# A change to a kernel

A Trainium2 kernel in raw Bass. Each change is traced through the code before it is run; then its result is given, and at the end why.

## The inputs

From the reference program:

~~~python
kernel_name = 'mk_adaln_d2_jaxref_r8_57b593'
~~~

The reference program's inputs, by name, type and shape:

~~~text
L0_attn_hidden_states: float32 [4, 256, 256]
L0_attn_W_qkvz: float32 [256, 12288]
L0_attn_W_ba: float32 [256, 64]
L0_attn_conv_w: float32 [8192, 4]
L0_attn_dt_bias: float32 [32]
L0_attn_A_log: float32 [32]
L0_attn_norm_weight: float32 [128]
L0_attn_W_out: float32 [4096, 256]
L0_ffn_wq_gate: int32 [704, 256]
L0_ffn_s_gate: float32 [704]
L0_ffn_wq_up: int32 [704, 256]
L0_ffn_s_up: float32 [704]
L0_ffn_wq_down: int32 [256, 704]
L0_ffn_s_down: float32 [256]
L0_c: float32 [4, 256]
L0_wmod: float32 [256, 1536]
L1_attn_wq: float32 [256, 256]
L1_attn_wk: float32 [256, 256]
L1_attn_wv: float32 [256, 256]
L1_attn_wo: float32 [256, 256]
L1_ffn_factors: float32 [8, 256, 256]
L1_ffn_bias: float32 [256]
L1_c: float32 [4, 256]
L1_wmod: float32 [256, 1536]
~~~

## The kernel

This version passes the check below. Parts that the changes do not touch are left out, as marked.

~~~python
import concourse.bass as bass
from concourse import mybir
from contextlib import ExitStack
import numpy as np
F32 = mybir.dt.float32
BF16 = mybir.dt.bfloat16
F32R = mybir.dt.float32r
I32 = mybir.dt.int32
ALU = mybir.AluOpType
ACT = mybir.ActivationFunctionType
AX = mybir.AxisListType
B, T, D = 4, 256, 256
P = 128
NC = T // P
NT = B * NC
KC = D // P
NKH, R = 16, 2
NVH = NKH * R
# ... lines 19 to 21 left out
BLK = 32
NBLK = P // BLK
HALF = P // 2
SLOTS = NC * NBLK * B * R
# ... lines 26 to 30 left out
MODS = 6
def build(nc, x_d, wqkvz_d, wba_d, convw_d, dtb_d, alog_d, nw_d, wout_d, wg_d, sg_d, wu_d, su_d, wd_d, sd_d,
# ... lines 33 to 35 left out
    def sem(name):
        if name not in sems:
            sems[name] = outer.enter_context(nc.semaphore(name))
        return sems[name]
    def wait(eng, name, value):
        if isinstance(value, int) and value <= 0:
            return
        eng.wait_ge(sem(name), value)
    class Chain:
        def __init__(self, eng, name):
            self.eng, self.name, self.n = eng, name, 0
        def after(self, ins):
            ins.then_inc(sem(self.name), 1)
            self.n += 1
            self.eng.wait_ge(sem(self.name), self.n)
    with outer:
        def sb(name, shape, dt=F32, ctx=outer):
# ... lines 53 to 59 stand in the diff
        x = sb("x", [P, NT, D])
        xn = sb("xn", [P, NT, D])
        hT = sb("hT", [P, KC, B * T])
        eye = sb("eye", [P, T])
        modT = sb("modT", [P, 2, MODS * KC, B])
# ... lines 65 to 69 left out
        ident = eye[:, 0:P]
        def ln_vector(dve, i, ready):
            for b in range(B + 1):
# ... lines 73 to 79 left out
                if b > 0:
                    dve.wait_ge(sem("ln_rstd"), 2 * (i * B + b))
                    for t in range(NC * (b - 1), NC * b):
                        nc.vector.tensor_scalar(xn[:, t, :], x[:, t, :], mv[:, t, 0:1], rstd[:, t:t + 1],
                                                ALU.subtract, ALU.mult).then_inc(sem("ln_norm"), 1)
        def ln_pool(pool, i):
            for b in range(B):
                ts = slice(NC * b, NC * (b + 1))
                pool.wait_ge(sem("ln_mv"), i * NT + NC * (b + 1))
                nc.gpsimd.tensor_scalar(vare[:, ts], mv[:, ts, 1], 1e-5, None, ALU.add).then_inc(sem("ln_rstd"), 1)
                pool.wait_ge(sem("ln_rstd"), 2 * (i * B + b) + 1)
                nc.gpsimd.tensor_tensor(rstd[:, ts], vare[:, ts], mhalf[:, ts], ALU.pow).then_inc(sem("ln_rstd"), 1)
        def ln_turn(pe, i, b, banks=(0, 1)):
# ... lines 93 to 95 left out
            for k in range(KC):
                for c in range(NC):
                    last = nc.tensor.transpose(bank[banks[b % 2]][:, k * T + c * P:k * T + (c + 1) * P],
                                               xn[:, NC * b + c, k * P:(k + 1) * P], ident)
# ... lines 100 to 103 left out
        def ln_place(act, i, b, layer, shift, scale, banks=(0, 1)):
            act.wait_ge(sem("ln_tr"), i * B + b + 1)
            for k in range(KC):
                nc.scalar.activation(hT[:, k, b * T:(b + 1) * T], bank[banks[b % 2]][:, k * T:(k + 1) * T],
                                     ACT.Identity, bias=modT[:, layer, shift * KC + k, b:b + 1],
                                     scale=modT[:, layer, scale * KC + k, b:b + 1]).then_inc(sem("ln_hT"), 1)
        def ln_scalar(act, i, layer, shift, scale):
            for b in range(B):
                ln_place(act, i, b, layer, shift, scale)
        beta = sb("beta", [P, NT, NVH])
# ... lines 114 to 116 left out
        with ExitStack() as s1:
# ... lines 118 to 123 left out
            wo = [sb(f"wo{p}", [P, R, D], ctx=s1) for p in range(2)]
# ... lines 125 to 146 left out
            Tt = sb("Tt", [SLOTS, BLK, BLK], ctx=s1)
            tmp = sb("tmp", [SLOTS, 256], ctx=s1)
            U = sb("U", [P, B, NC * R, HALF], ctx=s1)
            UT = sb("UT", [P, B, NC * R, P], ctx=s1)
            A1 = sb("A1", [P, 2 * NC * R, BLK], ctx=s1)
            A2 = sb("A2", [P, 2 * NC * R, HALF], ctx=s1)
# ... lines 153 to 159 left out
            OTs = sb("OTs", [P, R, NC, P], ctx=s1)
            craw = sb("craw", [B, 2, D], ctx=s1)
            csil = sb("csil", [P, 2, KC, B], ctx=s1)
            wba = sb("wba", [P, KC, NVH * 2], ctx=s1)
            dtb = sb("dtb", [P, NVH], ctx=s1)
            alog = sb("alog", [P, NVH], ctx=s1)
            ea = sb("ea", [P, NVH], ctx=s1)
# ... lines 167 to 176 stand in the diff
            def at(kh, b, per, k=0):
                return kh * (B * per) + (b * per + k)
            LEAD_QK, LEAD_GRAM, LEAD_VZ = 2 * B, 2 * B - 1, 3
# ... lines 180 to 186 left out
            def pe_qk(kh, p, b, t):
# ... lines 188 to 191 left out
                for k in range(KC):
                    for n, (w, h) in enumerate(PARTS):
# ... lines 194 to 212 left out
            def pe_v(kh, p, b, t):
# ... lines 214 to 218 left out
                for k in range(KC):
                    for n, (w, h) in enumerate(PARTS):
# ... lines 221 to 224 left out
            def pe_z(kh, p, b, c):
                if c == 0:
                    wait(nc.tensor, "conv_v", at(kh, b, 6, 6))
                for k in range(KC):
                    for n, (w, h) in enumerate(PARTS):
# ... lines 230 to 233 left out
            def pe_vt(kh, p, b, turned):
# ... lines 235 to 237 left out
                for c in range(NC):
                    for h in range(R):
                        n = c * R + h
                        last = nc.tensor.transpose(bVT[:, n * P:(n + 1) * P], sv[b % 2][:, h, c * P:(c + 1) * P], ident)
# ... lines 242 to 246 left out
            def pe_merge(kh, p, g, stage):
# ... lines 248 to 256 left out
                for i in range(2):
                    b = 2 * g + i
                    for m in range(NC * R):
# ... lines 260 to 262 left out
                        o32, o64 = slice(s * BLK, (s + 1) * BLK), slice(s * HALF, (s + 1) * HALF)
                        l1 = slice(256 + s * BLK, 256 + (s + 1) * BLK)
                        if stage == 0:
                            nc.tensor.matmul(bU[32:64, o32], low[0:32, 32:64], U[0:32, b, m, 0:32], start=True, stop=True)
# ... lines 267 to 276 left out
            def pe_solve(kh, p, b, n):
                half = bX[:, n % 2 * 256:n % 2 * 256 + 256]
# ... lines 279 to 413 left out
            def act_y(kh, p, b, c):
# ... lines 415 to 418 left out
                nc.scalar.activation(Y[:, c], bX[:, n % 2 * 256:n % 2 * 256 + 256].rearrange("p (h d) -> p h d", h=R),
                                     ACT.Copy).then_inc(sem("y"), 1)
            def act_merge(kh, p, g, stage):
# ... lines 422 to 425 left out
                if stage == 0:
                    nc.scalar.activation(A1[:].rearrange("p s n -> p (s n)"), bU[:, 0:256], ACT.Copy, scale=-1.0).then_inc(sem("u_evac"), 1)
                elif stage == 1:
                    nc.scalar.activation(U[32:64, bs, :, 0:32], level1(slice(32, 64)), ACT.Copy).then_inc(sem("u_evac"), 1)
                    nc.scalar.activation(UT[0:32, bs, :, 32:64], level1(slice(0, 32)), ACT.Copy).then_inc(sem("u_evac"), 1)
                    nc.scalar.activation(UT[64:96, bs, :, 96:128], level1(slice(64, 96)), ACT.Copy).then_inc(sem("u_evac"), 1)
                elif stage == 2:
                    nc.scalar.activation(A2[64:128].rearrange("p s n -> p (s n)"), bU[64:128, :], ACT.Copy, scale=-1.0).then_inc(sem("u_evac"), 1)
                else:
                    nc.scalar.activation(UT[0:64, bs, :, 64:128], bU[0:64, :].rearrange("p (b m n) -> p b m n", b=2, m=NC * R),
                                         ACT.Copy).then_inc(sem("u_evac"), 1)
# ... lines 437 to 444 left out
            def act_ogn(kh, p, b):
                wait(nc.scalar, "ro", at(kh, b, 1, 1))
                wait(nc.scalar, "ot", at(kh, b, 1))
                for c in range(NC):
                    for h in range(R):
                        n = c * R + h
                        nc.scalar.activation(ogn[:, c, h, :], og[b % 2][:, c, h, 0:DK], ACT.Copy, scale=ro[b % 2][:, n:n + 1]).then_inc(sem("ogn"), 1)
            def act_split_qk(kh, p):
                wait(nc.scalar, f"qk_in{p}", (kh - p) * 16 + 32)
                wait(nc.scalar, "qk_mm", at(kh - 1, 0, 1))
                nc.scalar.activation(wqk[p][0][:], rqk[:], ACT.Copy).then_inc(sem("wqk_high"), 1)
            def act_split_vz(kh, p):
                wait(nc.scalar, f"vz_in{p}", (kh - p) * 16 + 32)
                wait(nc.scalar, "z_mm", at(kh - 1, 0, 1))
                nc.scalar.activation(wvz[p][0][:], rvz[:], ACT.Copy).then_inc(sem("wvz_high"), 1)
            def act_turn(kh, half):
                wait(nc.scalar, "t_step", kh * NTS + (2 + BLK - 2 if half == 0 else NTS))
                wait(nc.scalar, "t_out1", kh * 32)
                rows = slice(half * BLK // 2, (half + 1) * BLK // 2)
                nc.scalar.activation(Tt[:, :, rows], Tn[:, rows, :].rearrange("s j i -> s i j"), ACT.Copy).then_inc(sem("t_turned"), 1)
            def act_ots(kh, p, b):
                wait(nc.scalar, "ot", at(kh, b, 1, 1))
                wait(nc.scalar, "f", at(kh, b, 1))
                nc.scalar.activation(OTs[:].rearrange("p h c t -> p (h c t)"), bOT[:], ACT.Copy).then_inc(sem("ots"), 1)
# ... lines 469 to 514 left out
            def dve_tap(kh, p, b, name, bk, dst, first, s):
                for t in range(2):
# ... lines 517 to 521 left out
                    nc.vector.scalar_tensor_tensor(d, bk[:, t * T:(t + 1) * T - s], cw[p][:, first + t, TAPS - 1 - s:TAPS - s], d,
                                                   ALU.mult, ALU.add).then_inc(sem("conv_" + name), 1)
            def dve_scan(kh, p, b, n):
                if kh == 0:
                    wait(nc.vector, "alb_act", b + 1)
# ... lines 527 to 530 left out
                if n < R:
                    nc.vector.tensor_tensor_scan(E1[:, h, :], alb[p][:, h, b * T:(b + 1) * T], eye[:], 0.0,
                                                 ALU.mult, ALU.add).then_inc(sem("scan"), 1)
                else:
                    nc.vector.tensor_tensor_scan(E2[:, h, :], alb[p][:, h, b * T + P:(b + 1) * T], ident, 0.0,
                                                 ALU.mult, ALU.add).then_inc(sem("scan"), 1)
# ... lines 537 to 547 left out
            def dve_bet(kh, p):
                src = beta[:, :, kh * R:kh * R + R] if isinstance(kh, int) else beta[:, :, bass.ds(kh * R, R)]
                nc.vector.tensor_copy(bet[p][:], src).then_inc(sem("bet"), 1)
            def dve_wo(kh, p):
                wait(nc.vector, "wo_in", (kh + 1) * 16)
                wait(nc.vector, "nw_scaled", 1)
                nc.vector.tensor_scalar(wo[p][:], wo[p][:], nw[:, 0:1], None, ALU.mult).then_inc(sem("wo_scaled"), 1)
            def dve_scales(kh, p, b):
# ... lines 556 to 558 left out
                nc.vector.tensor_scalar(nrm[:, b], bG2[:, 256:260], 1e-6, None, ALU.add).then_inc(sem("nrm"), 1)
# ... lines 560 to 563 left out
                nc.vector.tensor_tensor(cj[i][:], bet[p][:, NC * b:NC * (b + 1), :], rcn[i][:].unsqueeze(2).broadcast_to([P, NC, R]),
                                        ALU.mult).then_inc(sem("cj"), 1)
            def dve_bp(kh, p, b, c):
# ... lines 567 to 570 left out
                for h in range(R):
# ... lines 572 to 577 left out
                    nc.vector.scalar_tensor_tensor(dst, g, cj[i][:, c, h:h + 1], e, ALU.mult, ALU.mult).then_inc(sem("bp"), 1)
# ... lines 579 to 581 left out
            def dve_og(kh, p, b):
                for c in range(NC):
# ... lines 584 to 587 left out
                    nc.vector.scalar_tensor_tensor(og[b % 2][:, c, :, 0:DK], bO[:, c * 256:(c + 1) * 256].rearrange("p (h d) -> p h d", h=R),
                                                   vsc[p][:, b, c:c + 1], zs[:, b, c, :].rearrange("p (h d) -> p h d", h=R), ALU.mult, ALU.mult).then_inc(sem("og"), 1)
            def dve_acc(kh, p, b):
# ... lines 591 to 593 left out
                nc.vector.tensor_tensor(a, a, bF[:], ALU.add).then_inc(sem("acc"), 1)
# ... lines 595 to 632 left out
            def pool_vpow(kh, p):
                wait(nc.gpsimd, "nrm", (kh + 1) * B)
                wait(nc.gpsimd, "og", (kh - 1) * B * 2)
                nc.gpsimd.tensor_tensor(vsc[p][:], nrm[:], npow[:].unsqueeze(1).broadcast_to([P, B, 4]), ALU.pow).then_inc(sem("vpow"), 1)
# ... lines 637 to 644 left out
            def pool_inverse_start(kh):
                wait(nc.gpsimd, "t_out0", kh * 32)
                wait(nc.gpsimd, "t_turned", 2 * kh)
                pool_step_done(nc.gpsimd.memset(Tn[:], 0.0), kh * NTS + 1)
                pool_step_done(nc.gpsimd.affine_select(out=Tn[:], in_=Tn[:], compare_op=ALU.not_equal, fill=1.0, base=0,
                                                       pattern=[[1, BLK], [-1, BLK]], channel_multiplier=0), kh * NTS + 2)
# ... lines 651 to 675 left out
            def sp_load_alb(kh):
                p = kh % 2
                if kh == 1:
                    wait(nc.sync, "ln_norm", NT)
                    wait(nc.sync, "alpha_out", 16)
                wait(nc.sync, "scan", at(kh - 1, 0, 4))
                nc.sync.dma_start(alb[p].rearrange("p r t -> p (r t)"),
                                  alpha_dr[kh * R:(kh + 1) * R, :].rearrange("(o r) t -> o (r t)", o=1).broadcast_to([P, R * B * T]))\
# ... lines 684 to 695 left out
            def sp_blocks_in(kh, b):
                wait(nc.sync, "bp", at(kh, b, 4, 4))
                wait(nc.sync, "blk_in", kh * 16 * 2 * NBLK)
                for n in range(NBLK):
                    r = slice(n * BLK, (n + 1) * BLK)
                    nc.sync.dma_start(blkin_dr[n, b].rearrange("c h j i -> j (c h) i"),
                                      BP[kh % 2][r, b, 0:4 * R:2, r]).then_inc(sem(f"blk_dr{b}"), 16)
            def sp_blocks_turn(kh, lo, hi):
# ... lines 704 to 706 left out
                for n in range(NBLK):
                    s = slice((n * B + lo) * PER_B, (n * B + hi) * PER_B)
                    nc.sync.dma_start(Dm[s].rearrange("s j i -> s (j i)"),
                                      blkin_dr[n, lo:hi].rearrange("b c h j i -> (b c h) (j i)")).then_inc(sem("blk_in"), 16)
            def sp_blocks_out(kh):
                wait(nc.sync, "t_step", (kh + 1) * NTS)
                for i, (dr, src) in enumerate(((tinv_dr, Tn), (ttin_dr, Tt))):
# ... lines 714 to 717 left out
                    for g in range(2):
                        nc.sync.dma_start(dr[2 * g:2 * g + 2].rearrange("n b c h j i -> (n b c h) (j i)"),
                                          src[g * SLOTS // 2:(g + 1) * SLOTS // 2].rearrange("s j i -> s (j i)")).then_inc(sem(f"t_out{i}"), 16)
            def sp_blocks_read(kh, g):
                bs = slice(2 * g, 2 * g + 2)
# ... lines 723 to 725 left out
                for n in range(NBLK - 1):
                    r = slice(n * BLK, (n + 1) * BLK)
                    nc.sync.dma_start(U[r, bs, :, n % 2 * BLK:(n % 2 + 1) * BLK].rearrange("p b m i -> p (b m) i"),
                                      tinv_dr[n, bs].rearrange("b c h j i -> j (b c h) i")).then_inc(sem(f"t_in0{g}"), 16)
                wait(nc.sync, "t_out1", (kh + 1) * 32)
                for n in range(NBLK):
                    r = slice(n * BLK, (n + 1) * BLK)
                    nc.sync.dma_start(UT[r, bs, :, r].rearrange("p b m i -> p (b m) i"),
# ... lines 734 to 736 left out
            def _(sp):
                for l, c_d in enumerate((c0_d, c1_d)):
                    sp.dma_start(craw[:, l, :], c_d).then_inc(sem("c_in"), 16)
                wmod_src = [w_d.rearrange("(k p) n -> p k n", p=P) for w_d in (wmod0_d, wmod1_d)]
                sp.dma_start(wmod[:, 0, :, 0:2 * D], wmod_src[0][:, :, 0:2 * D]).then_inc(sem("wmod_in0"), 16)
                def load_x(b):
                    sp.dma_start(x[:, NC * b:NC * (b + 1), :], x_d[b].rearrange("(c p) d -> p c d", p=P)).then_inc(sem(f"x_in{b}"), 16)
# ... lines 744 to 748 left out
                sp.dma_start(wba[:], wba_d.rearrange("(k p) n -> p k n", p=P)).then_inc(sem("wba_in"), 16)
                sp.dma_start(dtb[:], dtb_d.rearrange("(o h) -> o h", o=1).broadcast_to([P, NVH])).then_inc(sem("wba_in"), 16)
                sp.dma_start(alog[:], alog_d.rearrange("(o h) -> o h", o=1).broadcast_to([P, NVH])).then_inc(sem("wba_in"), 16)
                sp.dma_start(nw[:], nw_d.rearrange("(p o) -> p o", o=1)).then_inc(sem("nw_in"), 16)
                sp_load_vz(0)
                for k in range(KC):
                    sp.dma_start(wmod[:, 0, k, 2 * D:MODS * D], wmod_src[0][:, k, 2 * D:MODS * D]).then_inc(sem("wmod_in1"), 16)
                sp.dma_start(wmod[:, 1], wmod_src[1]).then_inc(sem("wmod_in1"), 16)
                sp_load_qk(1)
# ... lines 758 to 768 stand in the diff
                sp_blocks_turn(0, B - 1, B)
                sp_load_qk(2)
                sp_load_alb(2)
# ... lines 772 to 777 stand in the diff
                    sp_blocks_in(kh + 1, B - 1)
                    sp_blocks_turn(kh + 1, B - 1, B)
                    sp_blocks_read(kh, 1)
# ... lines 781 to 792 left out
                sp.wait_ge(sem("scan"), 4 * NG)
# ... lines 794 to 799 left out
            def _(pe):
                pe.wait_ge(sem("const"), 3)
                pe.wait_ge(sem("c_in"), 32)
                for l in range(2):
                    for k in range(KC):
                        n = l * KC + k
# ... lines 806 to 827 stand in the diff
                        for k in range(KC):
                            last = nc.tensor.matmul(bank[7][:, t * 2 * NVH:(t + 1) * 2 * NVH], hT[:, k, t * P:(t + 1) * P], wba[:, k, :],
                                                    start=(k == 0), stop=(k == KC - 1))
                    last.then_inc(sem("ba_proj"), 1)
                def spread_alpha(b):
                    wait(pe, "alb_act", b - 1)
                    for r in range(R):
                        for c in range(NC):
                            last = nc.tensor.matmul(bank[5 + b % 2][:, r * T + c * P:r * T + (c + 1) * P],
# ... lines 837 to 845 stand in the diff
                    if kh == 0:
                        pe.wait_ge(sem("hh"), b + 1)
                        pe.wait_ge(sem("hl"), b + 1)
                    for t in range(2):
                        pe_qk(kh, kh, b, t)
                def lead_gram(g):
                    kh, b = divmod(g, B)
# ... lines 853 to 859 stand in the diff
                for b in range(2, B):
                    ba_proj(b - 2)
                    ln_turn(pe, 0, b, (5, 6))
# ... lines 863 to 897 stand in the diff
                                pe_z(0, 0, b - 1, c)
                        for t in range(2):
                            pe_v(0, 0, b, t)
                        if b:
# ... lines 902 to 907 stand in the diff
                pe_ot(NKH - 1, 1, B - 1, 2 * NG)
                for c in range(NC):
                    pe_f(NKH - 1, 1, B - 1, c)
            @block.scalar
            def _(act):
# ... lines 913 to 920 stand in the diff
                    act_tap0(g // B, g // B, g % B, "qk", bQK, cqk, 0)
                def lead_silu(g):
                    act_silu_qk(g // B, g // B, g % B)
                def place_alpha(b):
# ... lines 925 to 936 stand in the diff
                    ln_place(act, 0, b, 0, 0, 1, (5, 6))
                    act.wait_ge(sem("ln_hT"), KC * (b + 1))
                    nc.scalar.activation(hh[:, :, b * T:(b + 1) * T], hT[:, :, b * T:(b + 1) * T], ACT.Copy).then_inc(sem("hh"), 1)
# ... lines 940 to 945 left out
                lead_tap0(0)
                act.wait_ge(sem("g_log"), 1)
                nc.scalar.activation(gx, gu, ACT.Exp).then_inc(sem("alpha"), 1)
# ... lines 949 to 972 stand in the diff
                    lead_tap0(g)
# ... lines 974 to 979 stand in the diff
                        act_tap0(0, 0, b, "v", bV, cv, 2)
                        if b:
                            act_vs(0, 0, b - 1)
                        act_silu_v(0, 0, b)
                act_silu_z(0, 0, LEAD_VZ - 1)
                act_split_qk(2, 0)
                act_turn(0, 0)
                act_turn(0, 1)
                steps(act_step, 0, 0)
                for kh in range(1, NKH):
                    steps(act_step, kh, kh % 2)
# ... lines 991 to 993 left out
            def _(dve):
# ... lines 995 to 997 left out
                for b in range(B):
                    dve.wait_ge(sem("hh"), b + 1)
                    bs = slice(b * T, (b + 1) * T)
                    nc.vector.tensor_tensor(hl[:, :, bs], hT[:, :, bs], hh[:, :, bs].bitcast(F32), ALU.subtract).then_inc(sem("hl"), 1)
                gc = Chain(dve, "g_chain")
                dve.wait_ge(sem("wba_in"), 48)
                dve.wait_ge(sem("ba_proj"), B)
                gc.after(nc.vector.tensor_tensor(gx.rearrange("p t (h r) -> p t h r", r=R), ba(1).rearrange("p (t h) r -> p t h r", t=NT),
                                                 dtb[:].rearrange("p (h r) -> p h r", r=R).unsqueeze(1).broadcast_to([P, NT, NKH, R]), ALU.add))
                nc.vector.scalar_tensor_tensor(gn, gx, -1.0, gx, ALU.mult, ALU.min).then_inc(sem("g_neg"), 1)
                dve.wait_ge(sem("g_act"), 2)
                nc.vector.tensor_scalar(gw, gu, 1.0, None, ALU.add).then_inc(sem("gw"), 1)
                dve.wait_ge(sem("gw"), 1)
                gc.after(nc.vector.tensor_scalar(gd, gw, -1.0, 1e-30, ALU.add, ALU.add))
                gc.after(nc.vector.reciprocal(gd, gd))
                dve.wait_ge(sem("g_act"), 3)
                gc.after(nc.vector.scalar_tensor_tensor(gl, gl, 1e-30, gd, ALU.add, ALU.mult))
                gc.after(nc.vector.tensor_tensor(gl, gl, gu, ALU.mult))
                gc.after(nc.vector.scalar_tensor_tensor(gl, gx, 0.0, gl, ALU.max, ALU.add))
                nc.vector.scalar_tensor_tensor(gu, gl, -1.0, ea[:].unsqueeze(1).broadcast_to([P, NT, NVH]), ALU.mult, ALU.mult)\
# ... lines 1018 to 1034 left out
                nc.vector.tensor_scalar(nw[:], nw[:], float(DK) ** 0.5, None, ALU.mult).then_inc(sem("nw_scaled"), 1)
# ... lines 1036 to 1042 left out
                for g in range(B, LEAD_QK):
# ... lines 1044 to 1049 left out
                    if g < LEAD_GRAM:
                        lead_scans(g)
                    if b < LEAD_VZ:
# ... lines 1053 to 1058 stand in the diff
                for kh in range(1, NKH):
                    steps(dve_step, kh, kh % 2)
                dve_acc(NKH - 1, 1, B - 1)
            @block.gpsimd
            def _(pool):
# ... lines 1064 to 1069 left out
                for t, v in ((ones[:], 1.0), (npow[:, 0:2], -0.5), (npow[:, 2:4], 0.5),
                             (og[0][:, :, :, DK:DK + 1], (DK * DK * 1e-6) ** 0.5), (og[1][:, :, :, DK:DK + 1], (DK * DK * 1e-6) ** 0.5)):
                    nc.gpsimd.memset(t, v).then_inc(sem("const1a"), 1)
# ... lines 1073 to 1078 stand in the diff
                def split_low(name, p, r, w):
# ... lines 1080 to 1102 stand in the diff
                        pool_step(kh, kh % 2, b)
# ... lines 1104 to 1113 stand in the diff
            nc.vector.tensor_tensor(xv, xv, t_out, ALU.add).then_inc(sem(mark), 1)
        wn1 = sb("wn1", [P, 4, KC, D])
        with ExitStack() as s2:
            wraw = [sb(f"wraw{i}", [P, HT, D], I32, ctx=s2) for i in range(2)]
            draw = sb("draw", [P, KC, HID], I32, ctx=s2)
            wsc = sb("wsc", [P, 3, HT], ctx=s2)
            wnat = [sb(f"wnat{i}", [P, HT, D], ctx=s2) for i in range(2)]
            dnat = sb("dnat", [P, KC, HID], ctx=s2)
            wT = [sb(f"wT{i}", [P, KC, HT * P], ctx=s2) for i in range(2)]
            dT = sb("dT", [P, HT, D], ctx=s2)
            gsil = sb("gsil", [P, 2, 512], ctx=s2)
            hact = sb("hact", [P, HT, B * T], ctx=s2)
            rt = sb("rt2", [P, NC, D], ctx=s2)
            block = s2.enter_context(nc.Block())
            def rows(m):
# ... lines 1129 to 1137 stand in the diff
                    sp.dma_start(wsc[:, i, 0:HT - 1], s_d[0:(HT - 1) * P].rearrange("(m p) -> p m", p=P), allow_slow_non_contiguous=True).then_inc(sem("ffn_w_in"), 16)
                    sp.dma_start(wsc[0:HREM, i, HT - 1:HT], s_d[(HT - 1) * P:HID].rearrange("(p o) -> p o", o=1)).then_inc(sem("ffn_w_in"), 16)
                sp.dma_start(draw[:], wd_d.rearrange("(m p) d -> p m d", p=P)).then_inc(sem("ffn_w_in"), 16)
                sp.dma_start(wsc[:, 2, 0:KC], sd_d.rearrange("(m p) -> p m", p=P), allow_slow_non_contiguous=True).then_inc(sem("ffn_w_in"), 16)
                for i, w_d in enumerate((wq1_d, wk1_d, wv1_d, wo1_d)):
                    sp.dma_start(wn1[:, i], w_d.rearrange("(m p) d -> p m d", p=P)).then_inc(sem("w1_in"), 16)
# ... lines 1144 to 1147 left out
            def _(dve):
                ch = Chain(dve, "ffn_chain")
                for b in range(B):
                    dve.wait_ge(sem(f"x_in{b}"), 32)
                    residual(ch, rt[:], b, acc[:, NC * b:NC * (b + 1), :], 0, 0, "res0a")
                ln_vector(dve, 1, lambda b: dve.wait_ge(sem("res0a"), b + 1))
                dve.wait_ge(sem("ffn_w_in"), 160)
                for i in range(2):
                    for m in range(HT):
                        r = rows(m)
                        nc.vector.tensor_scalar(wnat[i][0:r, m, :], wraw[i][0:r, m, :], -128.0, wsc[0:r, i, m:m + 1],
                                                ALU.add, ALU.mult).then_inc(sem("deq"), 1)
                for m in range(KC):
                    nc.vector.tensor_scalar(dnat[:, m, :], draw[:, m, :], -128.0, wsc[:, 2, m:m + 1],
                                            ALU.add, ALU.mult).then_inc(sem("deq"), 1)
                for n in range(2 * HT):
# ... lines 1164 to 1167 left out
                    nc.vector.tensor_tensor(hact[0:r, m, th * 512:(th + 1) * 512], gsil[0:r, n % 2, :], bank[4 + n % 2][0:r, :],
                                            ALU.mult).then_inc(sem("hact"), 1)
                for b in range(B):
                    dve.wait_ge(sem("down_mm"), b + 1)
# ... lines 1172 to 1178 stand in the diff
                    act.wait_ge(sem("wtr"), n + 1)
                    bk = bank[2 + n % 2]
                    if i < 2:
                        nc.scalar.activation(wT[i][:, :, m * P:m * P + r], bk[:, 0:2 * P].rearrange("p (k r) -> p k r", k=2)[:, :, 0:r],
                                             ACT.Copy).then_inc(sem("wT"), 1)
                    else:
                        nc.scalar.activation(dT[0:r, m, :], bk[0:r, 0:D], ACT.Copy).then_inc(sem("wT"), 1)
                for n in range(2 * HT):
                    th, m = divmod(n, HT)
                    r = rows(m)
                    act.wait_ge(sem("gate_mm2"), n + 1)
                    wait(act, "hact", n - 1)
# ... lines 1191 to 1197 stand in the diff
                    pe.wait_ge(sem("deq"), 2 * HT + KC if i == 2 else n + 1)
                    wait(pe, "wT", n - 1)
                    bk = bank[2 + n % 2]
                    for k in range(KC):
                        if i < 2:
                            last = nc.tensor.transpose(bk[:, k * P:k * P + r], wnat[i][0:r, m, k * P:(k + 1) * P], ident[0:r, 0:r])
                        else:
# ... lines 1205 to 1210 stand in the diff
                    r = rows(m)
                    wait(pe, "gsil", n - 1)
                    for k in range(KC):
# ... lines 1214 to 1221 left out
                for b in range(B):
                    pe.wait_ge(sem("hact"), HT * (b // 2 + 1))
                    wait(pe, "res0b", b - 1)
                    for c in range(NC):
                        t = NC * b + c
                        for m in range(HT):
                            r = rows(m)
                            last = nc.tensor.matmul(bank[6 + b % 2][:, c * D:(c + 1) * D], hact[0:r, m, t * P:(t + 1) * P], dT[0:r, m, :],
                                                    start=(m == 0), stop=(m == HT - 1))
                    last.then_inc(sem("down_mm"), 1)
        with ExitStack() as s3:
            wT1 = sb("wat", [P, 4, KC, D], ctx=s3)
# ... lines 1234 to 1249 left out
            rt = sb("rt3", [P, NC, D], ctx=s3)
# ... lines 1251 to 1262 left out
            def _(pool):
# ... lines 1264 to 1268 left out
                for i, first in enumerate((0, HD)):
                    for sign, base in ((1, -first), (-1, first + HD - 1)):
                        nc.gpsimd.affine_select(out=split[:, i], in_=split[:, i], compare_op=ALU.is_ge, fill=0.0, base=base,
# ... lines 1272 to 1275 left out
                for lo in (0, 2 * P):
                    nc.gpsimd.affine_select(out=amask[:, lo:lo + P], in_=amask[:, lo:lo + P], compare_op=ALU.is_ge, fill=1e30, base=0,
                                            pattern=[[-1, P]], channel_multiplier=1).then_inc(sem("amask"), 1)
                ln_pool(pool, 2)
                for q in range(2 * B):
# ... lines 1281 to 1283 left out
                    nc.gpsimd.tensor_copy(rsum[:, m].rearrange("p c (h e) -> p c h e", e=HD),
                                          rcp[:, m].unsqueeze(3).broadcast_to([P, NC, 2 * GR, HD])).then_inc(sem("rsum"), 1)
            @block.vector
            def _(dve):
                ln_vector(dve, 2, lambda b: None)
                dve.wait_ge(sem("split"), 5)
                nc.vector.tensor_reduce(sel[:], split[:], AX.X, ALU.add).then_inc(sem("sel"), 1)
                dve.wait_ge(sem("sel"), 1)
                for n in range(2 * 2 * KC):
                    th, i, m = n // 4, n // 2 % 2, n % 2
                    src, cols = bank[4 + n % 4][:], slice(th * 512, (th + 1) * 512)
                    if i == 0:
                        dve.wait_ge(sem("q1_act"), 3 * th + m + 1)
                        nc.vector.tensor_scalar(qp[:, m, 1, cols], src, sel[:, 1:2], None, ALU.mult).then_inc(sem("qk1_dve"), 1)
                    elif m == 1:
                        dve.wait_ge(sem("qk1_mm"), n + 1)
                        nc.vector.tensor_copy(kp[:, m, cols], src).then_inc(sem("qk1_dve"), 1)
                for b in range(0, B, 2):
                    dve.wait_ge(sem("v1_mm"), b + 1)
                    dve.wait_ge(sem("v10"), 1)
                    for par in range(2):
                        dst, src = v1_half(b, par)
                        nc.vector.tensor_copy(dst, src).then_inc(sem("v1_dve"), 1)
                ch = Chain(dve, "att_chain")
                dve.wait_ge(sem("amask"), 2)
                def masked(n):
# ... lines 1310 to 1313 left out
                    for c, (lo, hi) in enumerate(((0, P), (P, 3 * P))):
                        nc.vector.tensor_tensor_reduce(prob[:, n % NBUF, lo:hi], bank[rg][:, lo:hi], amask[:, lo:hi], 1.0, 1e30,
                                                       ALU.add, ALU.min, mn[:, b, i, c:c + 1]).then_inc(sem("masked"), 1)
# ... lines 1317 to 1326 left out
                def divided(q):
# ... lines 1328 to 1332 left out
                    nc.vector.tensor_tensor(atT[:, m, :], bank[6 + m][:, 0:T], rTs[:], ALU.mult).then_inc(sem("attn"), 1)
# ... lines 1334 to 1348 left out
            def _(act):
                for n in range(4 * KC):
                    i, k = divmod(n, KC)
                    act.wait_ge(sem("w1tr"), n + 1)
                    nc.scalar.activation(wT1[:, i, k, :], bank[2 + n % 2][:, 0:D], ACT.Copy, scale=-HS if i == 0 else 1.0).then_inc(sem("w1T"), 1)
                ln_scalar(act, 2, 1, 0, 1)
                act.wait_ge(sem("sel"), 1)
                for n in range(2 * 2 * KC):
                    th, i, m = n // 4, n // 2 % 2, n % 2
                    src, cols = bank[4 + n % 4][:], slice(th * 512, (th + 1) * 512)
                    if i == 0:
                        act.wait_ge(sem("qk1_mm"), n + 1)
                        nc.scalar.activation(qp[:, m, 0, cols], src, ACT.Copy, scale=sel[:, 0:1]).then_inc(sem("q1_act"), 1)
                    elif m == 0:
                        act.wait_ge(sem("qk1_mm"), n + 1)
                        nc.scalar.activation(kp[:, m, cols], src, ACT.Copy).then_inc(sem("q1_act"), 1)
                act.wait_ge(sem("v10"), 1)
                for b in range(1, B, 2):
                    act.wait_ge(sem("v1_mm"), b + 1)
                    for par in range(2):
                        dst, src = v1_half(b, par)
                        nc.scalar.activation(dst, src, ACT.Copy).then_inc(sem("v1_act"), 1)
# ... lines 1371 to 1376 left out
                for k in range(NG + 1):
                    for j in range(GR):
                        if k < NG:
                            exponents(GR * k + j)
                        if k >= 1 and j < 2:
# ... lines 1382 to 1384 left out
                            nc.scalar.activation(probT[:, n % NBT, :], bank[5][:, 0:3 * P], ACT.Copy).then_inc(sem("pt1"), 1)
# ... lines 1386 to 1480 left out
        with ExitStack() as s4:
# ... lines 1482 to 1487 left out
            def _(sp):
                sp.dma_start(fac[:], fac_d.rearrange("r (k p) e -> p r k e", p=P)).then_inc(sem("fac_in"), 16)
                sp.dma_start(biasb[:], bias_d.rearrange("(o e) -> o e", o=1).broadcast_to([P, D])).then_inc(sem("fac_in"), 16)
                for b in range(B):
                    sp.wait_ge(sem("res1b"), b + 1)
                    sp.dma_start(out_d[b].rearrange("(c p) d -> p c d", p=P), x[:, NC * b:NC * (b + 1), :]).then_inc(sem("out"), 16)
                sp.wait_ge(sem("out"), 16 * B)
# ... lines 1495 to 1501 left out
            def _(dve):
                ln_vector(dve, 3, lambda b: None)
                ch = Chain(dve, "fac_chain")
# ... lines 1505 to 1547 left out
~~~

## The check

Each version is built for the chip and then run in the instruction-level simulator with its race detector on. The run must end, and the outputs must be finite and agree with the reference within bounds. A version can fail by a data race, a semaphore race, a deadlock, NaN or inf, wrong values, a read of memory that it has not written, or a refusal by the build. The simulator fills memory that was never written with NaN and refuses most reads of bytes that still belong to an earlier tile.

## Change 1, to the kernel above

~~~diff
--- before.py
+++ after.py
@@ -53,7 +53,6 @@
             return ctx.enter_context(nc.sbuf_tensor(name, shape, dt))
         bank = [outer.enter_context(nc.psum_tensor(f"bank{i}", [P, 512], F32)) for i in range(8)]
         alpha_dr = nc.dram_tensor("alpha_scratch", [NVH, B * T], F32, kind="Internal").ap()
-        gates_dr = nc.dram_tensor("gates_scratch", [2 * 2, B, D], F32, kind="Internal").ap()
         blkin_dr = nc.dram_tensor("blk_in_scratch", [NBLK, B, NC, R, BLK, BLK], F32, kind="Internal").ap()
         tinv_dr, ttin_dr = (nc.dram_tensor(name, [NBLK, B, NC, R, BLK, BLK], F32, kind="Internal").ap()
                             for name in ("tinv_scratch", "tinv_t_scratch"))
@@ -167,10 +166,10 @@
             wmod = BP[1][:].rearrange("p b z t -> p (b z t)").rearrange("p (l k n) -> p l k n", l=2, k=KC)
             gx, gn, gu, gw, gl, gd = (Vs[:].rearrange("p b c h d -> p (b c h d)")[:, i * NT * NVH:(i + 1) * NT * NVH]
                                       .rearrange("p (t h) -> p t h", t=NT) for i in range(6))
-            mrow = [A2[0:B].rearrange("b s n -> b (s n)"), OTs[0:B].rearrange("b h c t -> b (h c t)")]
-            gabs = Tt[0:B].rearrange("b j i -> b (j i)")
-            gsign = UT[0:B].rearrange("p b u t -> p (b u t)")[:, 0:4 * D]
-            alpT = U[0:NVH].rearrange("p b u t -> p (b u t)")
+            alpT = Tt[0:NVH].rearrange("s j i -> s (j i)")
+            gcol = modT[:].rearrange("p l n b -> p (l n b)").rearrange("p (g r) -> p g r", g=4)[:, :, 2 * KC * B:3 * KC * B]
+            gabs = sb("gabs", [P, 4, KC * B], ctx=s1)
+            gpos = sb("gpos", [P, 4, KC * B], ctx=s1)
             bQK, bG1, bG2, bV, bVT, bF, bX, bO = bank
             bZ, bOT, bU = bV, bVT, bO
             NTS = 2 + 2 * (BLK - 1)
@@ -758,11 +757,8 @@
                 sp_load_wo(0)
                 sp.wait_ge(sem("alpha_t"), 2)
                 sp.dma_start(alpha_dr, alpT).then_inc(sem("alpha_out"), 16)
-                sp.wait_ge(sem("gates"), 2)
-                sp.dma_start(gates_dr.rearrange("g b d -> b g d"), gsign.rearrange("b (g d) -> b g d", g=4)).then_inc(sem("gates_out"), 16)
                 sp_load_alb(1)
                 sp_load_vz(1)
-                sp.wait_ge(sem("zero"), 2)
                 for b in range(B):
                     sp_blocks_in(0, b)
                 sp_blocks_turn(0, 0, B - 1)
@@ -772,6 +768,7 @@
                 for b in range(B - 1):
                     sp_blocks_in(1, b)
                 sp_blocks_out(0)
+                sp.wait_ge(sem("zero"), 2)
                 sp_blocks_read(0, 0)
                 for kh in range(NKH - 1):
                     sp_blocks_turn(kh + 1, 0, B - 1)
@@ -806,22 +803,15 @@
                         last = nc.tensor.transpose(bank[2][:, n * B:(n + 1) * B], craw[:, l, k * P:(k + 1) * P], ident[0:B, 0:B])
                 last.then_inc(sem("c_tr"), 1)
                 pe.wait_ge(sem("csil"), 1)
-                def modulation(l, ms):
+                def modulation(l, ms, bk=bF):
                     for m in ms:
                         for j in range(KC):
                             n = m * KC + j
                             for k in range(KC):
-                                last = nc.tensor.matmul(bank[3][:, (l * MODS * KC + n) * B:(l * MODS * KC + n + 1) * B],
+                                last = nc.tensor.matmul(bk[:, (l * MODS * KC + n) * B:(l * MODS * KC + n + 1) * B],
                                                         wmod[:, l, k, n * P:(n + 1) * P], csil[:, l, k, :],
                                                         start=(k == 0), stop=(k == KC - 1))
                     last.then_inc(sem("mod_mm"), 1)
-                def gate_rows(l):
-                    wait(pe, "mrow", l)
-                    for i, m in enumerate((2, 5)):
-                        for k in range(KC):
-                            last = nc.tensor.matmul(bank[4][0:B, i * D:(i + 1) * D], csil[:, l, k, :], wmod[:, l, k, m * D:(m + 1) * D],
-                                                    start=(k == 0), stop=(k == KC - 1))
-                    last.then_inc(sem("gate_mm"), 1)
                 def ba_proj(b):
                     pe.wait_ge(sem("ln_hT"), KC * (b + 1))
                     for t in range(NC * b, NC * (b + 1)):
@@ -837,9 +827,8 @@
                                                     gx[:, NC * b + c, r:r + 1].broadcast_to([P, P]), ident, start=True, stop=True)
                     last.then_inc(sem("alb_mm"), 1)
                 def turn_alpha(h):
-                    pe.wait_ge(sem("alb_act"), 3 + h)
                     for t in range(4 * h, 4 * (h + 1)):
-                        last = nc.tensor.transpose(bank[5 + h][0:NVH, t % 4 * P:(t % 4 + 1) * P], gx[:, t, :], ident)
+                        last = nc.tensor.transpose(bank[4 - h][0:NVH, t % 4 * P:(t % 4 + 1) * P], gx[:, t, :], ident)
                     last.then_inc(sem("alpha_tr"), 1)
                 def lead_qk(g):
                     kh, b = divmod(g, B)
@@ -853,7 +842,7 @@
                     pe_gram0(kh, kh, b)
                     pe_gram1(kh, kh, b)
                 pe.wait_ge(sem("wmod_in0"), 16)
-                modulation(0, (0, 1))
+                modulation(0, (0, 1), bank[3])
                 ln_turn(pe, 0, 0, (5, 6))
                 ln_turn(pe, 0, 1, (5, 6))
                 pe.wait_ge(sem("wba_in"), 48)
@@ -863,35 +852,36 @@
                 ba_proj(2)
                 ba_proj(3)
                 lead_qk(0)
-                pe.wait_ge(sem("wmod_in1"), 48)
-                pe.wait_ge(sem("modT"), 2)
-                modulation(0, (3, 4))
-                modulation(1, (0, 1, 3, 4))
                 pe.wait_ge(sem("alpha"), 1)
                 pe.wait_ge(sem("ln_hT"), KC * B)
                 spread_alpha(0)
+                lead_qk(1)
                 spread_alpha(1)
-                lead_qk(1)
                 pe.wait_ge(sem("const1"), 1)
                 lead_gram(0)
-                gate_rows(0)
+                pe.wait_ge(sem("modT"), 2)
+                turn_alpha(0)
+                turn_alpha(1)
                 spread_alpha(2)
                 spread_alpha(3)
                 lead_qk(2)
                 lead_gram(1)
-                turn_alpha(0)
-                turn_alpha(1)
-                gate_rows(1)
                 lead_qk(3)
                 lead_gram(2)
                 lead_gram(3)
-                pe.wait_ge(sem("modT"), 8)
-                pe.wait_ge(sem("mrow"), 2)
+                pe.wait_ge(sem("wmod_in1"), 48)
+                pe.wait_ge(sem("alb_act"), B)
+                pe.wait_ge(sem("alpha_t"), 2)
+                modulation(0, (2, 3))
                 for g in range(B, LEAD_QK):
                     b = g - B
                     lead_qk(g)
+                    if b == 0:
+                        modulation(0, (4, 5))
                     if b:
                         lead_gram(g - 1)
+                    if 0 < b < 3:
+                        modulation(1, range(3 * b - 3, 3 * b))
                     if b < LEAD_VZ:
                         if b:
                             for c in range(NC):
@@ -902,6 +892,7 @@
                             pe_vt(0, 0, b - 1, 0)
                 for c in range(NC):
                     pe_z(0, 0, LEAD_VZ - 1, c)
+                pe.wait_ge(sem("modT"), 2 * MODS)
                 steps(pe_step, 0, 0)
                 for kh in range(1, NKH):
                     steps(pe_step, kh, kh % 2)
@@ -913,8 +904,8 @@
                 act.wait_ge(sem("c_tr"), 1)
                 nc.scalar.activation(csil[:].rearrange("p l k b -> p (l k b)"), bank[2][:, 0:2 * KC * B], ACT.Silu).then_inc(sem("csil"), 1)
                 half = KC * B
-                def place_mod(l, m):
-                    src = bank[3][:, (l * MODS + m) * half:(l * MODS + m + 1) * half]
+                def place_mod(l, m, bk=bF):
+                    src = bk[:, (l * MODS + m) * half:(l * MODS + m + 1) * half]
                     nc.scalar.activation(modT[:, l, m * KC:(m + 1) * KC, :].rearrange("p k b -> p (k b)"), src,
                                          ACT.Copy, bias=float(m in (1, 4))).then_inc(sem("modT"), 1)
                 def lead_tap0(g):
@@ -925,12 +916,13 @@
                     act.wait_ge(sem("alb_mm"), b + 1)
                     nc.scalar.activation(alb[0][:, :, b * T:(b + 1) * T], bank[5 + b % 2][:].rearrange("p (r n) -> p r n", r=R),
                                          ACT.Copy).then_inc(sem("alb_act"), 1)
-                def place_gate_rows(l):
-                    act.wait_ge(sem("gate_mm"), l + 1)
-                    nc.scalar.activation(mrow[l], bank[4][0:B, :], ACT.Copy).then_inc(sem("mrow"), 1)
+                def place_mods(n, l, ms):
+                    act.wait_ge(sem("mod_mm"), n)
+                    for m in ms:
+                        place_mod(l, m)
                 act.wait_ge(sem("mod_mm"), 1)
-                place_mod(0, 0)
-                place_mod(0, 1)
+                place_mod(0, 0, bank[3])
+                place_mod(0, 1, bank[3])
                 act_split_qk(0, 0)
                 act.wait_ge(sem("modT"), 2)
                 for b in range(B):
@@ -949,24 +941,19 @@
                 nc.scalar.activation(beta[:].rearrange("p t (h r) -> p (t h) r", r=R), ba(0), ACT.Sigmoid).then_inc(sem("beta"), 1)
                 place_alpha(0)
                 lead_silu(0)
+                lead_tap0(1)
                 place_alpha(1)
-                lead_tap0(1)
-                act.wait_ge(sem("mod_mm"), 3)
-                for l, m in ((0, 3), (0, 4), (1, 0), (1, 1), (1, 3), (1, 4)):
-                    place_mod(l, m)
+                act_split_vz(0, 0)
+                for h in range(2):
+                    act.wait_ge(sem("alpha_tr"), h + 1)
+                    nc.scalar.activation(alpT[:, h * 512:(h + 1) * 512], bank[4 - h][0:NVH, :], ACT.Copy).then_inc(sem("alpha_t"), 1)
                 lead_silu(1)
                 place_alpha(2)
                 place_alpha(3)
                 lead_tap0(2)
-                place_gate_rows(0)
-                act_split_vz(0, 0)
+                act_split_qk(1, 1)
                 lead_silu(2)
-                for h in range(2):
-                    act.wait_ge(sem("alpha_tr"), h + 1)
-                    nc.scalar.activation(alpT[:, h * 512:(h + 1) * 512], bank[5 + h][0:NVH, :], ACT.Copy).then_inc(sem("alpha_t"), 1)
                 lead_tap0(3)
-                place_gate_rows(1)
-                act_split_qk(1, 1)
                 lead_silu(3)
                 for g in range(B, LEAD_QK):
                     b = g - B
@@ -974,6 +961,10 @@
                     lead_silu(g)
                     if b == 1:
                         act_split_vz(1, 1)
+                        place_mods(2, 0, (2, 3))
+                        place_mods(3, 0, (4, 5))
+                    if b > 1:
+                        place_mods(b + 2, 1, range(3 * b - 6, 3 * b - 3))
                     if b < LEAD_VZ:
                         if b:
                             act_silu_z(0, 0, b - 1)
@@ -1053,6 +1044,12 @@
                         for n in range(1, TAPS):
                             dve_tap(0, 0, b, "v", bV, cv, 2, n)
                 dve_split_vz(1, 1)
+                ch = Chain(dve, "gate_chain")
+                dve.wait_ge(sem("modT"), 2 * MODS)
+                ch.after(nc.vector.scalar_tensor_tensor(gabs[:], gcol, -1.0, gcol, ALU.mult, ALU.max))
+                ch.after(nc.vector.tensor_scalar(gabs[:], gabs[:], 0.25, None, ALU.max))
+                ch.after(nc.vector.tensor_scalar(gpos[:], gcol, 0.0, 2.0, ALU.is_ge, ALU.mult))
+                nc.vector.scalar_tensor_tensor(gcol, gpos[:], -1.0, gabs[:], ALU.add, ALU.mult).then_inc(sem("gates"), 1)
                 dve_split_qk(2, 0)
                 dve.wait_ge(sem("acc0"), 1)
                 steps(dve_step, 0, 0)
@@ -1073,6 +1070,8 @@
                     n += 1
                 pool.wait_ge(sem("const1a"), n)
                 nc.gpsimd.memset(tmp[:], 0.0).then_inc(sem("const1"), 1)
+                for t in (U, UT):
+                    nc.gpsimd.memset(t[:].rearrange("p b u t -> p (b u t)"), 0.0).then_inc(sem("zero"), 1)
                 ln_pool(pool, 0)
                 pool.wait_ge(sem("ln_tr"), B)
                 nc.gpsimd.memset(acc[:].rearrange("p t d -> p (t d)"), 0.0).then_inc(sem("acc0"), 1)
@@ -1080,23 +1079,10 @@
                     nc.gpsimd.tensor_tensor(w[p][1][:], r[:], w[p][0][:].bitcast(F32), ALU.subtract).then_inc(sem(f"{name}_split"), 1)
                 pool.wait_ge(sem("wvz_high"), 1)
                 split_low("wvz", 0, rvz, wvz)
-                ch = Chain(pool, "gate_chain")
-                for l in range(2):
-                    cols = slice(l * 2 * D, (l + 1) * 2 * D)
-                    pool.wait_ge(sem("mrow"), l + 1)
-                    ch.after(nc.gpsimd.tensor_scalar(gsign[:, cols], mrow[l], 0.0, 2.0, ALU.is_ge, ALU.mult))
-                    ch.after(nc.gpsimd.tensor_scalar(gsign[:, cols], gsign[:, cols], -1.0, None, ALU.add))
-                    ch.after(nc.gpsimd.tensor_tensor(gabs[:, cols], gsign[:, cols], mrow[l], ALU.mult))
-                    ch.after(nc.gpsimd.tensor_scalar(gabs[:, cols], gabs[:, cols], 0.25, None, ALU.max))
-                    nc.gpsimd.tensor_tensor(gsign[:, cols], gsign[:, cols], gabs[:, cols], ALU.mult).then_inc(sem("gates"), 1)
                 pool.wait_ge(sem("wqk_high"), 2)
                 split_low("wqk", 1, rqk, wqk)
-                pool.wait_ge(sem("alpha_out"), 16)
-                nc.gpsimd.memset(U[:].rearrange("p b u t -> p (b u t)"), 0.0).then_inc(sem("zero"), 1)
-                pool.wait_ge(sem("gates_out"), 16)
-                nc.gpsimd.memset(UT[:].rearrange("p b u t -> p (b u t)"), 0.0).then_inc(sem("zero"), 1)
+                pool_inverse_start(0)
                 pool_vpow(0, 0)
-                pool_inverse_start(0)
                 pool_inverse(0, 0, BLK - 1)
                 for kh in range(NKH):
                     for b in range(B):
@@ -1104,10 +1090,7 @@
         gates = sb("gates", [P, 2, 2, B, D])
         def residual(ch, t_out, b, branch, layer, m, mark):
             g = gates[:, layer, m, b, :].unsqueeze(1).broadcast_to([P, NC, D])
-            if b == 0:
-                nc.vector.wait_ge(sem("gate_in0"), 16)
-                if (layer, m) != (0, 0):
-                    nc.vector.wait_ge(sem("gate_in1"), 48)
+            nc.vector.wait_ge(sem("gates_act"), 2 * (2 * layer + m) + b // 2 + 1)
             wait(nc.vector, mark, b)
             ch.after(nc.vector.tensor_tensor(t_out, branch, g, ALU.mult))
             xv = x[:, NC * b:NC * (b + 1), :]
@@ -1129,9 +1112,6 @@
                 return P if m < HT - 1 else HREM
             @block.sync
             def _(sp):
-                for n in range(4):
-                    sp.dma_start(gates[:, n // 2, n % 2].rearrange("p b d -> p (b d)"),
-                                 gates_dr[n:n + 1].rearrange("g b d -> g (b d)").broadcast_to([P, B * D])).then_inc(sem(f"gate_in{min(n, 1)}"), 16)
                 for i, (w_d, s_d) in enumerate(((wg_d, sg_d), (wu_d, su_d))):
                     sp.dma_start(wraw[i][:, 0:HT - 1, :], w_d[0:(HT - 1) * P, :].rearrange("(m p) d -> p m d", p=P)).then_inc(sem("ffn_w_in"), 16)
                     sp.dma_start(wraw[i][0:HREM, HT - 1, :], w_d[(HT - 1) * P:HID, :]).then_inc(sem("ffn_w_in"), 16)
@@ -1172,7 +1152,15 @@
                     residual(ch, rt[:], b, bank[6 + b % 2][:].rearrange("p (c d) -> p c d", c=NC), 0, 1, "res0b")
             @block.scalar
             def _(act):
+                def place_gates(n):
+                    for h in range(2):
+                        act.wait_ge(sem("gates_mm"), 2 * n + h + 1)
+                        nc.scalar.activation(gates[:, n // 2, n % 2, 2 * h:2 * h + 2, :].rearrange("p b d -> p (b d)"),
+                                             bank[4 + 2 * (n % 2) + h][:], ACT.Copy).then_inc(sem("gates_act"), 1)
+                place_gates(0)
                 ln_scalar(act, 1, 0, 3, 4)
+                for n in range(1, 4):
+                    place_gates(n)
                 for n in range(3 * HT):
                     i, m = divmod(n, HT)
                     r = rows(m)
@@ -1191,7 +1179,20 @@
                     nc.scalar.activation(gsil[0:r, n % 2, :], bank[2 + n % 2][0:r, :], ACT.Silu).then_inc(sem("gsil"), 1)
             @block.tensor
             def _(pe):
+                def spread_gates(n):
+                    l, m = n // 2, (2, 5)[n % 2]
+                    wait(pe, "gates_act", 2 * (n - 1))
+                    for b in range(B):
+                        for k in range(KC):
+                            last = nc.tensor.matmul(bank[4 + 2 * (n % 2) + b // 2][:, (b % 2 * KC + k) * P:(b % 2 * KC + k + 1) * P],
+                                                    modT[:, l, m * KC + k, b:b + 1].broadcast_to([P, P]), ident, start=True, stop=True)
+                        if b % 2:
+                            last.then_inc(sem("gates_mm"), 1)
+                spread_gates(0)
+                spread_gates(1)
                 ln_tensor(pe, 1)
+                spread_gates(2)
+                spread_gates(3)
                 for n in range(3 * HT):
                     i, m = divmod(n, HT)
                     r = rows(m)
@@ -1205,6 +1206,7 @@
                             last = nc.tensor.transpose(bk[0:r, k * P:(k + 1) * P], dnat[:, k, m * P:m * P + r], ident)
                     last.then_inc(sem("wtr"), 1)
                 pe.wait_ge(sem("ln_hT"), 2 * KC * B)
+                pe.wait_ge(sem("gates_act"), 8)
                 pe.wait_ge(sem("wT"), 3 * HT)
                 for n in range(2 * HT):
                     th, m = divmod(n, HT)
~~~

### Trace

1. Hunks in order.
- `gates_dr` goes.
- `alpT` moves from U to `Tt[0:NVH]`. `gcol` is a view of modT. `gabs` and `gpos` become new [P,4,8] tiles. `mrow` and `gsign` go.
- SP: the gates wait and store go. `zero` >= 2 moves after `sp_blocks_out(0)`.
- PE: `modulation` takes a bank (default bF = bank 5), `gate_rows` goes, `turn_alpha` uses banks 4 and 3, and the schedule is reordered, ending in a `modT` >= 12 wait.
- ACT: `place_mods` is new; alpha, split and gate placement is reordered.
- DVE: a new four-op gate chain on modT.
- Pool: U/UT memsets move early, the gate chain goes, and `pool_inverse_start(0)` precedes `pool_vpow`.
- Second block: `residual` waits on `gates_act`, the gate loads go, and `spread_gates` (PE, banks 4-7) and `place_gates` (ACT) are new.

2. Shapes. SLOTS = 2*4*4*2 = 64 and NVH = 32, so `Tt[0:32]` is legal. 32*32 = 1024 = B*T, the row of `alpha_dr`. ACT writes two 512 halves, which fill it. modT flattens to 2*12*4 = 96; with g=4, r is 24, and 16:24 is the third m of each triple: m=2 and m=5 of each layer. That gives [P,4,8], matching `gabs`.

3. Can `act_turn(0, 0)` overwrite Tt while the alpha store still reads it? Pool's `alpha_out` wait is gone. SP still waits `alpha_out` 16 inside `sp_load_alb(1)`, before it issues any `sp_blocks_turn`. `act_turn` waits `t_step` 32. The body of `pool_inverse` is not printed, but its solve steps consume the blocks those later SP loads deliver. The order holds along blk_in, then t_step.

4. U/UT zeroing. Nothing printed aliases them any more. SP waits `zero` 2 before `sp_blocks_read(0, 0)`, their first DMA writer, and two memsets each add 1. The earlier `sp_blocks_in` and turn calls touch BP, DRAM and Dm only. Neither needs zeroed U.

5. `turn_alpha` banks. h=0 writes bank 4, which has no earlier printed user once `gate_rows` is gone. h=1 writes bank 3, last read by `place_mod(0, 0/1, bank[3])`, and PE waits `modT` 2 first. gx is complete, since `alpha` 1 was waited on earlier. The next writers are `pe_v` on bank 3 and `pe_vt` on bank 4, and PE passes `pe.wait_ge(sem("alpha_t"), 2)` before them.

6. Could the new ACT order block? ACT: place_alpha(0), silu(0), tap0(1), place_alpha(1), split_vz(0), then alpha_tr. PE: spread(0), qk(1), spread(1), gram(0), turn 0, turn 1. gram(0) needs silu(0), which ACT has passed. tap0(1) needs qk(1), which needs the taps of 0. `act_split_qk(1, 1)` needs the load SP issued before its `alpha_t` wait. No cycle appears in the printed part.

7. modulation in bank 5. `pe.wait_ge(sem("alb_act"), B)` means all four alpha evacuations of banks 5 and 6 are done. Counts: the first call gives 1, (0,(2,3)) 2, (0,(4,5)) at g=4 3, (1,0..2) at g=5 4, (1,3..5) at g=6 5. ACT: b=1 waits 2 and 3, b=2 waits 4 with range(0,3), b=3 waits 5 with range(3,6). modT totals 2+2+2+3+3 = 12 = 2*MODS. `pe_f` comes after the modT 12 wait, so bank 5 is free for steps.

8. Does DVE overwrite wmod, which is `BP[1]`, while PE still needs it? wmod holds 2*2*1536 = 6144 floats, so each b of BP[1] is 1536: b=0 is l0k0, b=1 l0k1, b=2 l1k0, b=3 l1k1. `dve_bp` for g=4 needs gram(4), which PE issues at g=5, after modulation (0,(4,5)) at g=4. Matmuls complete in order, as the Trainium skill says of TensorE. gram(5) at g=6 lets b=1 be overwritten, layer 0 only, already finished. Calls 4 and 5 read layer 1, that is b=2 and 3. gram(6) comes at g=7, after call 5. Each overwrite trails its last reader. `wmod_in1` 48 is three DMAs, waited before the first of these reads.

9. Can PE write bank 5 while ACT reads it? At g=5 PE runs qk(5), gram(4), modulation (1,0..2), columns 48-71. ACT at g=5, after silu(5), reads columns 16-47 with waits of 2 and 3 only. No printed semaphore orders call 4 against these reads; likewise call 5 against the b=2 reads. The bytes are disjoint, so there is no byte race. The PSUM page warns of a collision for simultaneous same-bank, same-quadrant access. In time, silu(5) must follow the DVE taps of 5, while PE needs only gram(4) and twelve N=4 matmuls, so PE is probably finished first. The cross-iteration case (call 5 against the b=1 reads) seems held by `pe_v` needing bZ emptied by `act_silu_z`, whose lines are partly left out. This stays an open risk.

10. wmod and csil are read as before. `place_mod` bias is 1 only for m in (1,4), correct for gates m=2 and 5.

11. DVE chain. max(-g,g), max 0.25, (g>=0)*2, then (gpos-1)*gabs: the same sign rule as the removed one, +1 at zero. `ch.after` waits between dependent ops. `modT` 12 needs ACT's b=3 turn, which needs DVE taps already issued. No cycle. The only later readers of these columns are in the next block.

12. Pool. Dropping the mrow and alpha_out waits removes only gate and U hazards. `pool_inverse_start(0)` writes Tn earlier; Tn's allocation is left out and nothing printed aliases it.

13. spread_gates. The stationary operand is modT[.,b] broadcast to [P,P] and moving is ident, so out[i,j] = modT[j], giving column k*128+j: the row replicated on all partitions. n=0 fills banks 4,5; n=1 fills 6,7; n=2 waits `gates_act` 2 (banks 4,5 emptied); n=3 waits 4. `gates_mm` rises once per odd b, 2 per n, matching 2n+h+1. Each bank's 512 columns equal gates [2,256].

14. residual waits: (0,0) 1,1,2,2; (0,1) 3,3,4,4; later layers up to 8, each met. PE does spread 0 and 1, then `ln_tensor`; ACT does place 0, then `ln_scalar`; DVE residual needs 1 and 2: no deadlock. FFN matmuls wait `gates_act` 8 before reusing banks 4-7, and transposes use 2 and 3.

15. Space: 256 bytes are added per partition in s1. The total cannot be formed.

16. Weighing. Values, counts and the wmod overlay close. The riskiest byte access is modulation reading `BP[1]` during the leads, closed by gram(6) following call 5. What remains is the same-bank, disjoint-column use of bank 5 in step 9, a possible bank conflict that timing probably avoids. The forecast is a pass, with a bank conflict as the main alternative.

Verdict before the run: it passes the check (chance of passing: 71 in 100).

### Result

The version failed with a data race.

~~~text
PsumBankConflict: PSUM bank conflict (core 0): Activation READ(bank5) and the earlier PE WRITE(bank5) both use PSUM bank 5, partitions 0-31, and nothing orders them: the earlier instruction is PE instruction #210 and engine Activation is only synchronized with PE instructions through #192.
Prior Instruction I-1628 :  PE Matmult out=[dt.float32@bank5_set+68:[[512, 128], [1, 4]]] in=[dt.float32@csil_set+12:[[16, 128], [1, 4]], dt.float32@BP1_set+5248:[[6144, 128], [1, 128]]] start_tensor_calc=False stop_tensor_calc=True tile_size=(128, 128) tile_position=(0, 0)  update:S[mod_mm]++1
Current Instruction I-9325 : ACT Activation wait:S[mod_mm]>=2 out=[dt.float32@modT_set+16:[[96, 128], [1, 8]]] in=[dt.float32@bank5_set+16:[[512, 128], [1, 8]], 0, 1, 0] func=ActivationFunctionType.Copy  update:S[modT]++1
~~~

## Trying a fix

Step 9 found this: ACT's bank 5 read at column 16 waits only `mod_mm` >= 2, while PE's write at column 68 belongs to the fourth call. Call 5 against earlier reads is the same slip; all bank 5 reads must follow the fifth call.

~~~diff
--- before.py
+++ after.py
@@ -962,8 +962,7 @@
                     if b == 1:
                         act_split_vz(1, 1)
-                        place_mods(2, 0, (2, 3))
-                        place_mods(3, 0, (4, 5))
-                    if b > 1:
-                        place_mods(b + 2, 1, range(3 * b - 6, 3 * b - 3))
+                    if b == B - 1:
+                        place_mods(5, 0, range(2, MODS))
+                        place_mods(5, 1, range(MODS))
                     if b < LEAD_VZ:
                         if b:
~~~

ACT now reads bank 5 only after `mod_mm` reaches 5, and PE's next use of the bank follows `modT` >= 12. The count stays 2 + 4 + 6 = 12. `lead_silu(7)` already depends on PE work issued after the fifth call, so no new cycle appears. Buffers and space are unchanged. The remaining risk is a second fault in left-out aliases or in the gate work of the second block, which this conflict could have hidden. Chance of passing: 86 in 100.

The patched version passed the check.

The run confirms that the conflict is gone and that none hid behind it; the patched version was not run on a chip. The try's claim about `lead_silu(7)` rests on waits in left-out lines; the run shows only that the new order does not deadlock. The patch cures the fault and gives up draining early columns while later modulation calls run. "all bank 5 reads must follow the fifth call" is too strong: the alpha reads come earlier, and `modT` waits on PE before calls 4 and 5 would also order the pairs.

## Why change 1 failed

The PSUM page asks for a guard by bank and quadrant, whatever the address. The starting kernel was protected by `act.wait_ge(sem("mod_mm"), 3)` ahead of its six later placements, a count that covered all its modulation calls.

A chip has no arbitration here. If the accesses coincide, the skill page gives `PSUM_COLLISION` and mostly wrong reads. Whether they would coincide was not tested on a chip.

The trace in hindsight. Step 9 had the exact pair: "No printed semaphore orders call 4 against these reads". It then weighed timing, "PE is probably finished first", and step 16 turned that into a pass. What was assumed is that likely separation in time counts as order.

The printed code sufficed: ACT waits 2 and 3 at b=1 while PE issues the call that raises `mod_mm` to 4, and PE's next printed `modT` wait, `2 * MODS`, stands after the loop. Step 9's second pair has the same gap; the patched version has neither.

Step 7 checked that the counts add up, but not what PE may already be writing once a count is met. Step 16 also named the `BP[1]` overlay as the riskiest access, though that one closed and bank 5 had not.

To carry over. When matmuls write several column ranges of one PSUM bank and another engine drains them in parts, check that each drain waits for, or holds back, every later matmul into that bank and quadrant. A guess about which finishes first is not an order.
